# A change to a kernel

A Trainium2 kernel in raw Bass. Each change is traced through the code before it is run; then its result is given, and at the end why.

## The inputs

From the reference program:

~~~python
kernel_name = 'mk_prb_d1_jaxref_r8_cb12b9'
~~~

The reference program's inputs, by name, type and shape:

~~~text
L0_attn_x: float32 [2, 1024, 128]
L0_attn_wq: float32 [128, 1024]
L0_attn_wk_down: float32 [128, 64]
L0_attn_wv_down: float32 [128, 64]
L0_attn_wk_up: float32 [32, 128]
L0_attn_wv_up: float32 [32, 128]
L0_attn_wo: float32 [1024, 128]
L0_ffn_Wqkv: float32 [6, 128, 3072]
L0_ffn_q_scale: float32 [6, 64]
L0_ffn_k_scale: float32 [6, 64]
L0_ffn_Wo: float32 [6, 1024, 128]
L0_ffn_ln_g: float32 [6, 128]
L0_ffn_ln_b: float32 [6, 128]
L0_ffn_W1: float32 [6, 128, 682]
L0_ffn_b1: float32 [6, 682]
L0_ffn_W2: float32 [6, 341, 128]
L0_ffn_b2: float32 [6, 128]
~~~

## The kernel

This version passes the check below. Parts that the changes do not touch are left out, as marked.

~~~python
from contextlib import ExitStack
import numpy as np
import concourse.bass as bass
from concourse import mybir
F32 = mybir.dt.float32
F32R = mybir.dt.float32r
BF16 = mybir.dt.bfloat16
ALU = mybir.AluOpType
ACT = mybir.ActivationFunctionType
AXX = mybir.AxisListType.X
AXXY = mybir.AxisListType.XY
P = 128
B, T, D = 2, 1024, 128
# ... lines 14 to 18 left out
DEPTH, LH, LD, WIN = 6, 16, 64, 32
HALF = LD // 2
HD = LH * LD
NP = LH // 2
NW = P // WIN
QK_SCALE = 8.0
FF = int(D * 4 * 2 / 3)
FJ = [(0, 128), (128, 128), (256, FF - 256)]
CH = 512
# ... lines 28 to 34 stand in the diff
KB = 6
NQ = 4
STEPS_OF_LAYER = TILES
LAST_TILE = DEPTH * TILES - 1
STEPS = DEPTH * TILES + 5
LOOPED = DEPTH * NC - 2
NSTEP = B * KV * (NT // 2) * REP
# ... lines 42 to 47 stand in the diff
SPANS = ((DEPTH * NC - 2, 0, CH), (DEPTH * NC - 1, 0, 2 * P), (DEPTH * NC - 1, 2 * P, CH))
SPAN_GATES = ((0, 1, 7), (1, 2, 3), (2, 3, 7))
SPAN_VALUES = ((4, 5, 0), (4, 5, 0), (4, 5, 0))
SPAN_DOWN = (7, 1, 6)
def shape_constants():
    c = np.zeros((P, C_N), np.float32)
    i = np.arange(P)
    c[:, C_ID:C_ID + P] = np.eye(P)
    c[:, C_1] = 1.0
# ... lines 57 to 65 stand in the diff
    t = np.arange(T, dtype=f)
    freqs = t[:, None] * inv_freq[None, :]
    base = (half + f(0.4 * LD)) / f(1.4 * LD)
    power = (t - f(T // 2)) / f(WIN // 2)
    scale = np.power(base[None, :], power[:, None])
    cos, sin = np.cos(freqs), np.sin(freqs)
# ... lines 72 to 74 left out
    tabs = np.concatenate(tabs, axis=1).astype(f).reshape(NT, P, 4 * LD).transpose(1, 0, 2)
    return c, np.ascontiguousarray(tabs)
def build(nc, x, wqT, wkd4, wvd, wkuT, wvuT, wo, wqk, wvo, w1, w2, par, sca, cst_d, tab_d, out):
    ctx = ExitStack()
    with ctx:
        def sb(name, shape, dtype=F32):
            return ctx.enter_context(nc.sbuf_tensor(name, shape, dtype))
        def sem(name):
            return ctx.enter_context(nc.semaphore(name))
        cst = sb("cst", [P, C_N])
        parv = sb("parv", [P, 2, V_N])
        b1p = sb("b1p", [P, 6])
        sca_s = sb("sca_s", [P, 4 * LD])
        tabs = sb("tabs", [P, NT, 4 * LD])
        qkH = sb("qkH", [P, 2, HD], F32R)
        qkL = sb("qkL", [P, 2, HD], F32R)
        qkraw = sb("qkraw", [P, 2, HD])
        w1w = sb("w1w", [P, B * T], F32R)
        W1H, W1L = w1w[:, 0:2 * FF], w1w[:, 2 * FF:4 * FF]
        W1 = sb("W1", [P, 2 * FF])
        W2 = sb("W2", [P, 2, 3, D])
        xsH = sb("xsH", [P, B, T + 1], F32R)
        xsL = sb("xsL", [P, B, T + 1], F32R)
        xs = sb("xs", [P, B, T + 1])
        xnw = sb("xnw", [P, 3 * CH], F32R)
        quarters = [xnw[:, CH * i:CH * (i + 1)] for i in range(3)] + [w1w[:, 4 * FF:4 * FF + CH]]
        xnH, xnL = quarters[0:2], quarters[2:4]
        MH = sb("MH", [P, NQ, NQ, D], F32R)
        gq2 = sb("gq2", [P, 2, T], F32R)
        ML = gq2.rearrange("p z t -> p (z t)").rearrange("p (q m n) -> p q m n", q=NQ, m=NQ)
        vst = sb("vst", [P, 2, 2 * CH])
        gK = [quarters[0:2], quarters[2:4]]
        gQ = [a.rearrange("p q m n -> p (q m n)")[:, T * z:T * (z + 1)] for a in (MH, ML) for z in range(2)]
        stH, stL = (w1w[:, CH * z:CH * (z + 1)] for z in range(2))
        staged = [(stH, stL), tuple(quarters[2:4])]
# ... lines 110 to 116 stand in the diff
        small = sb("small", [P, 512])
        gmx = small[:, 0:3]
        gsum = [small[:, 16 + 8 * z:24 + 8 * z] for z in range(2)]
        grec = [small[:, 32 + 8 * z:40 + 8 * z] for z in range(2)]
        rs = small[:, 64:64 + 7 * 33].rearrange("p (k n) -> p k n", k=7)
        rin = small[:, 370:436].rearrange("p (i n) -> p i n", i=2)
# ... lines 123 to 129 left out
        lns = sb("lns", [P, 2, D])
        lnx = sb("lnx", [P, D])
        zrow = sb("zrow", [1, D // 2])
        arena = sb("arena", [P, 19456])
        kT = arena[:, 0:NP * KB * WIN].rearrange("p (k t) -> p k t", k=NP)
        qT = arena[:, 1536:2560].rearrange("p (k t) -> p k t", k=NP)
        kc, ks, qc, qs = (arena[:, 2560 + HD * i:2560 + HD * (i + 1)] for i in range(4))
        sqk, sqq = (arena[:, 6656 + HD * i:6656 + HD * (i + 1)] for i in range(2))
        ptile = arena[:, 8704:9728].rearrange("p (k t) -> p k t", k=NP)
        gl = [arena[:, 9728 + CH * j:9728 + CH * (j + 1)] for j in range(3)]
        vw = arena[:, 11264:11264 + RV * HD].rearrange("p (s n) -> p s n", s=RV)
        WVO = arena[:, 17408:19456].rearrange("p (z k n) -> p z k n", z=2, k=NP)
# ... lines 142 to 147 left out
        def block_of(k, b):
            n = NW * k + b
# ... lines 150 to 165 left out
        WVO0 = qkraw.rearrange("p z (k n) -> p z k n", k=NP)
        raw = [tabs[:, o:o + 2, :].rearrange("p a n -> p (a n)") for o in (4, 6)]
        banks = ctx.enter_context(nc.psum_tensor("banks", [P, 8 * 512], F32))
        def bk(i):
            return banks[:, 512 * i:512 * i + 512]
        def two(i):
            return banks[:, 512 * i:512 * i + 1024]
        def halves(i):
            return two(i).rearrange("p (o k t) -> p k o t", o=2, k=NP)
        s = {}
        for n in ("gw_mm ln_xT wvo_mm gL_mm gS_mm gA_mm gB_mm gC_mm gK_mm gQ_mm gV_mm gX_mm gy_mm go_mm "
                  "gw_cp x_init wvo_cp gK_up gQ_up graw va_cp gL_exp gS_exp gA_cp grc_cp "
                  "st_bn st_ag st_eps ln_x0 rs_0 gK_lo gQ_lo gL_max gS_max gB_cp gC_cp grec gy_n g_add "
# ... lines 179 to 185 stand in the diff
            s[n] = sem(n)
        c_in, qk_in, wvo_in, w1_in, sca_in, tab_in = (
            sem(n) for n in ("c_in", "qk_in", "wvo_in", "w1_in", "sca_in", "tab_in"))
        w2_in = [sem("w2_in0"), sem("w2_in1")]
        par_in = [sem("par_in0"), sem("par_in1")]
# ... lines 191 to 198 left out
        def half_of_probs(a):
            p = prob[:, LAST_TILE % 2, :].rearrange("p (z h c) -> p z h c", z=2, h=LH)[:, :, NP * a:NP * (a + 1), :]
            d = den[:, NP * a:NP * (a + 1)].rearrange("p (z h c) -> p z h c", z=1, c=1).to_broadcast([P, 2, NP, WIN])
            return p, d
        block = ctx.enter_context(nc.Block())
        def tile_at(G):
            return divmod(G % TILES, NT)
        def is_tile(G):
            return 0 <= G <= LAST_TILE
# ... lines 208 to 228 left out
        def scores_long(t):
            return two(2 * (t % 2))
# ... lines 231 to 239 left out
        for it in range(B * KV - 1):
            for at, unit in ((6, ("K", it + 1, 0)), (8, ("K", it + 1, 1)), (10, ("Q", it + 1, 0)), (13, ("Q", it + 1, 1))):
                extras[NT // 2 * REP * it + at] = [unit]
# ... lines 243 to 245 left out
        def bank_of(unit):
            if unit in extras[-1][2:4]:
                return 2 + unit[2] if unit[0] == "Q" else 2
            return 4 + units.index(unit) % 2
        def vacated(unit):
            u = units.index(unit) - 2
# ... lines 252 to 257 left out
        def _(sp):
# ... lines 259 to 265 left out
            sp.dma_start(cst[:, :], cst_d).then_inc(c_in, 16)
# ... lines 267 to 340 left out
            def place_values(k, g):
                if k <= LAST_TILE:
                    sp.wait_ge(s[f"v_cp{g}"], k + 1)
                    after(sp, "o_mm", k - 1)
                    for q in range(2 * g, 2 * g + 2):
                        for w in range(NW):
                            sp.dma_start(block_of(k, w)[WIN * q:WIN * (q + 1), :], vst[WIN * w:WIN * (w + 1), g, CH * (q % 2):CH * (q % 2 + 1)])\
# ... lines 348 to 380 left out
            for c in range(NC):
                sp.wait_ge(s["fin_add"], c + 1)
                tiles = slice(4 * c, 4 * c + 4 if c < NC - 1 else TILES - 2)
# ... lines 384 to 388 left out
        def _(pool):
            pool.memset(xs[:, :, 0:1], 0.0).then_inc(s["zeroed"], 1)
            pool.memset(zrow[:, :], 0.0).then_inc(s["zeroed"], 1)
            def rounded(w, wH, name):
                one = cst[:, C_1:C_1 + 1].to_broadcast([P, w.shape[-1]])
                pool.tensor_tensor(wH, w, one, ALU.mult).then_inc(s[name], 1)
            def scale_table(l, n, count):
                pool.wait_ge(tab_in, 16 * (1 + n // (NT // 2)) if l == 0 else 32 + 16 * (NT * (l - 1) + n + 1))
                pool.wait_ge(sca_in, 16 * l + 16)
                pool.tensor_tensor(tabs[:, n, :], tabs[:, n, :], sca_s[:, :], ALU.mult).then_inc(s["tab"], 1)
            def lower_shifted(c):
                b, t0 = divmod((c % NC) * CH, T)
                pool.wait_ge(s["xs_H"], c + 1)
                pool.tensor_tensor(xsL[:, b, t0:t0 + CH], xs[:, b, t0:t0 + CH], xsH[:, b, t0:t0 + CH], ALU.subtract)\
                    .then_inc(s["xs_L"], 1)
            def normalised(n, name):
                pool.tensor_scalar(Xt[:, n, :], res[:, n, :], gag[:, n, 0:1], rs[:, 2, n:n + 1], ALU.subtract, ALU.mult).then_inc(s[name], 1)
# ... lines 406 to 409 left out
            rounded(ident, identR, "gmask")
            rounded(caus, causR, "gmask")
            def newton(x, h, y, q, count):
                pool.tensor_scalar(h, x, -0.5, None, ALU.mult).then_inc(s["rs_1"], 1)
                pool.tensor_scalar(y.bitcast(mybir.dt.int32), x.bitcast(mybir.dt.int32), -0.5, float(0x5F3759DF),
                                   ALU.mult, ALU.add).then_inc(s["rs_1"], 1)
                for k in range(3):
                    pool.wait_ge(s["rs_1"], count + 4 * k + 2)
                    pool.tensor_tensor(q, y, y, ALU.mult).then_inc(s["rs_1"], 1)
                    pool.wait_ge(s["rs_1"], count + 4 * k + 3)
                    pool.tensor_tensor(q, q, h, ALU.mult).then_inc(s["rs_1"], 1)
# ... lines 421 to 423 left out
                    pool.tensor_tensor(y, y, q, ALU.mult).then_inc(s["rs_1"], 1)
# ... lines 425 to 429 left out
            def shifted(c):
# ... lines 431 to 433 left out
                pool.tensor_copy(xs[0:64, b, t0:t0 + CH], x[0:64, :]).then_inc(s["xs"], 1)
                pool.wait_ge(s["zeroed"], 2)
                pool.wait_ge(s["xs"], 2 * c + 1)
                pool.tensor_copy(xs[64:128, b, t0 + 1:t0 + 1 + CH], x[64:128, :]).then_inc(s["xs"], 1)
                pool.wait_ge(s["xs"], 2 * c + 2)
            def upper_first(c):
                b, t0 = divmod(c * CH, T)
                pool.wait_ge(s["xs"], 2 * c + 2)
                rounded(xs[:, b, t0:t0 + CH], xsH[:, b, t0:t0 + CH], "xs_H")
            def lower_weights(l, z, nameH, nameL):
                pool.wait_ge(s[nameH], l + 1)
                pool.tensor_tensor(qkL[:, z, :], qkraw[:, z, :], qkH[:, z, :], ALU.subtract).then_inc(s[nameL], 1)
            for n in range(NT // 2):
                scale_table(0, n, n + 1)
            pool.wait_ge(qk_in, 16)
            for z, (upper, lower) in enumerate((("wk_H", "wk_L"), ("wq_H", "wq_L"))):
# ... lines 450 to 455 stand in the diff
                    for h in range(REP):
                        pool.wait_ge(gQ_in[h], 128)
                k = gK[it % 2][z]
                rounded(raw[0], k, "gK_up")
                pool.wait_ge(s["gK_up"], 2 * it + z + 1)
                pool.tensor_tensor(k[64:128, :], raw[0][64:128, :], k[64:128, :], ALU.subtract).then_inc(s["gK_lo"], 1)
                pool.wait_ge(s["gK_lo"], 2 * it + z + 1)
            def split_queries(it, z):
# ... lines 464 to 466 left out
                rounded(raw[1], stH, "gQ_up")
# ... lines 468 to 482 left out
            pool.memset(kT[:, :, (KB - 1) * WIN:KB * WIN], 0.0).then_inc(s["look"], 1)
            pool.wait_ge(s["ones"], 2)
            def heads(a):
                return a.rearrange("p (h k) -> p h k", h=LH)
            def over(a, k):
                return a.rearrange("p (h o) -> p h o", o=1).to_broadcast([P, LH, k])
# ... lines 489 to 492 left out
            def scale_probs(k):
                if is_tile(k) and k < LAST_TILE:
                    pool.wait_ge(s["s_inv"], k + 1)
                    p = prob[:, k % 2, :].rearrange("p (z h c) -> p z h c", z=2, h=LH)
                    d = den[:, :].rearrange("p (z h c) -> p z h c", z=1, c=1).to_broadcast([P, 2, LH, WIN])
                    pool.tensor_tensor(p, p, d, ALU.mult).then_inc(s["p_nrm"], 1)
# ... lines 499 to 506 left out
            def clear_lookback(k):
                if is_tile(k) and k > 0 and k % NT == 0:
                    at = (NW * k - 1) % KB * WIN
                    pool.wait_ge(s["s_mm"], k)
                    pool.memset(kT[:, :, at:at + WIN], 0.0).then_inc(s["look"], 1)
            def row_shifts(k):
                if is_tile(k):
                    pool.wait_ge(s["rk"], k + 5)
                    pool.tensor_scalar(nmr[:, k % 2:k % 2 + 1], ag[:, k % 2, 0:1], rs[:, 4, 32:33], -1.0, ALU.mult, ALU.mult)\
                        .then_inc(s["row_mr"], 1)
            def seeds(k):
                if 0 <= k <= LAST_TILE + 1:
# ... lines 519 to 525 left out
                    pool.tensor_scalar(rs[:, 1, :].bitcast(mybir.dt.int32), rs[:, 0, :].bitcast(mybir.dt.int32), -0.5,
                                       float(0x5F3759DF), ALU.mult, ALU.add).then_inc(s["r_y0"], 1)
                    pool.wait_ge(s["r_y0"], k + 1)
                    pool.tensor_tensor(rs[:, 2, :], rs[:, 1, :], rs[:, 1, :], ALU.mult).then_inc(s["r_q"], 1)
                    after(pool, "y_ln", k)
                    pool.wait_ge(s["r_q"], k + 1)
                    pool.tensor_tensor(rs[:, 3, :], rs[:, 2, :], rs[:, 0, :], ALU.mult).then_inc(s["r_r"], 1)
            def refine(k):
                if 0 <= k <= LAST_TILE + 1:
                    pool.wait_ge(s["y_exp"], k + 1)
                    after(pool, "q_nrm", min(k, LAST_TILE + 1))
                    after(pool, "ln_x", min(k - 4, LAST_TILE))
                    pool.tensor_tensor(rs[:, 4, :], rs[:, 1, :], rs[:, 6, :], ALU.mult).then_inc(s["rk"], 1)
            def scale_keys(k):
                if is_tile(k):
                    pool.wait_ge(s["rk"], k + 1)
                    pool.wait_ge(s["k_add"], k + 1)
                    pool.tensor_tensor(heads(kc), heads(kc), over(rs[:, 4, 0:LH], LD), ALU.mult).then_inc(s["k_nrm"], 1)
            def scale_queries(k):
                if is_tile(k):
                    pool.wait_ge(s["rk"], k + 1)
                    pool.wait_ge(s["q_add"], k + 1)
                    pool.tensor_tensor(heads(qc), heads(qc), over(rs[:, 4, LH:2 * LH], LD), ALU.mult).then_inc(s["q_nrm"], 1)
# ... lines 549 to 553 left out
            def next_key_weights(k):
                if is_tile(k) and k % TILES == TILES - 1 and k < LAST_TILE:
                    lower_weights(k // TILES + 1, 0, "wk_H", "wk_L")
            def next_query_weights(k):
                if is_tile(k) and k % TILES == TILES - 1 and k < LAST_TILE:
                    lower_weights(k // TILES + 1, 1, "wq_H", "wq_L")
# ... lines 560 to 583 left out
            pool.tensor_tensor(p, p, d, ALU.mult).then_inc(s["p_nrm"], 1)
# ... lines 585 to 587 left out
            pool.tensor_scalar(lnx[:, :], lns[:, 1, :], ag_end[0][:, 0:1], newt1[:, 2, 0:1], ALU.subtract, ALU.mult).then_inc(s["ln_x"], 1)
# ... lines 589 to 592 left out
        def _(act):
            act.preload_act_table_set("natural_log_exp_and_others")
            act.wait_ge(s["gw_mm"], 1)
            act.activation(gqw, bk(6)[:, 0:KV * P].rearrange("p (k n) -> p k n", k=KV), ACT.Copy, scale=G_SCALE).then_inc(s["gw_cp"], 1)
            def columns_in(g4, bank):
                b, t0 = divmod(4 * g4, NT)
                act.activation(X[:, b, P * t0:P * (t0 + 4)], bk(bank), ACT.Copy).then_inc(s["x_init"], 1)
# ... lines 600 to 602 left out
            def unit_out(unit):
                kind, n, z = unit
                bank = bank_of(unit)
                if kind == "K":
                    act.wait_ge(s["gK_mm"], 2 * n + z + 1)
                    if n == 0:
                        act.activation(gK[0][z], bk(bank), ACT.Copy).then_inc(s["gK_up"], 1)
                    else:
                        after(act, "gK_lo", 2 * n + z)
                        act.activation(raw[0], bk(bank), ACT.Copy).then_inc(s["graw"], 1)
                if kind == "Q":
                    act.wait_ge(s["gQ_mm"], 2 * n + z + 1)
                    if n == 0:
                        act.activation(staged[z][0], bk(bank), ACT.Copy).then_inc(s["gQ_up"], 1)
                    else:
                        after(act, "gQ_lo", 2 * n + z)
                        act.activation(raw[1], bk(bank), ACT.Copy).then_inc(s["graw"], 1)
                if kind == "V":
                    act.wait_ge(s["gV_mm"], n + 1)
                    act.activation(gva[:, NT * n:NT * (n + 1), :], bk(bank).rearrange("p (t n) -> p t n", t=NT), ACT.Copy).then_inc(s["va_cp"], 1)
# ... lines 623 to 625 left out
            for unit in extras[-1]:
                unit_out(unit)
# ... lines 628 to 634 left out
            def folded_outputs():
                act.wait_ge(s["wvo_mm"], 2)
                act.activation(gvo, bk(7)[:, 0:2 * D].rearrange("p (k n) -> p k n", k=KV), ACT.Copy).then_inc(s["wvo_cp"], 1)
            def shifted(c, x):
                b, t0 = divmod((c % NC) * CH, T)
                act.activation(xs[0:64, b, t0:t0 + CH], x[0:64, :], ACT.Copy).then_inc(s["xs"], 1)
                act.activation(xs[64:128, b, t0 + 1:t0 + 1 + CH], x[64:128, :], ACT.Copy).then_inc(s["xs"], 1)
            def upper_shifted(c):
                b, t0 = divmod((c % NC) * CH, T)
                act.wait_ge(s["xs"], 2 * c + 2)
                act.activation(xsH[:, b, t0:t0 + CH], xs[:, b, t0:t0 + CH], ACT.Copy).then_inc(s["xs_H"], 1)
            def upper_weights(l, z, name):
                act.wait_ge(qk_in, 16 * l + 16)
                act.activation(qkH[:, z, :], qkraw[:, z, :], ACT.Copy).then_inc(s[name], 1)
# ... lines 649 to 662 left out
            def last_blocks(t):
# ... lines 664 to 666 left out
                act.activation(gptL[t // REP % 2][:, h, 4:4 + nb, :], bk(bank_of(("B", t, 0)))[:, 0:P * nb].rearrange("p (k t) -> p k t", k=nb),
                               ACT.Copy).then_inc(s["gB_cp"], 1)
            def short_blocks(t):
# ... lines 670 to 672 left out
                act.activation(gptS[t // REP % 2][:, h, 0:nb, :], bk(bank_of(("C", t, 0)))[:, 0:P * nb].rearrange("p (k t) -> p k t", k=nb),
                               ACT.Copy).then_inc(s["gC_cp"], 1)
            def inverses(q):
                act.wait_ge(s["gy_mm"], q + 1)
                after(act, "gy_n", q)
                act.activation(grc, bk(7)[:, 2 * P:4 * P], ACT.Copy).then_inc(s["grc_cp"], 1)
            def long_steps():
                exp_long(0)
                exp_short(0)
                for t in range(NSTEP):
# ... lines 683 to 692 left out
                    for unit in extras.get(t, []):
                        unit_out(unit)
# ... lines 695 to 698 left out
            def square_keys(k):
                if is_tile(k):
                    act.wait_ge(s["k_mm"], k + 1)
                    after(act, "k_ss", k)
                    act.activation(sqk, two(0), ACT.Square).then_inc(s["k_sq"], 1)
            def next_key_upper(k):
                if is_tile(k) and k % TILES == TILES - 1 and k < LAST_TILE:
                    act.wait_ge(s["k_mm"], k + 1)
                    upper_weights(k // TILES + 1, 0, "wk_H")
            def square_queries(k):
                if is_tile(k):
                    act.wait_ge(s["q_mm"], k + 1)
                    after(act, "q_ss", k)
                    act.activation(sqq, two(0), ACT.Square).then_inc(s["q_sq"], 1)
            def next_query_upper(k):
                if is_tile(k) and k % TILES == TILES - 1 and k < LAST_TILE:
                    act.wait_ge(s["q_mm"], k + 1)
                    upper_weights(k // TILES + 1, 1, "wq_H")
            def copy_keys(k):
                if is_tile(k):
                    act.wait_ge(s["kT_mm"], k + 1)
                    after(act, "s_mm", k)
                    first = NW * k % KB // 2
                    at = kT.rearrange("p k (o t) -> p k o t", t=2 * WIN)
                    at = at[:, :, 2::-2, :] if first == 2 else at[:, :, first:first + 2, :]
                    act.activation(at, halves(2), ACT.Copy).then_inc(s["kT_cp"], 1)
            def copy_queries_T(k):
                if is_tile(k):
                    act.wait_ge(s["qT_mm"], k + 1)
                    after(act, "s_mm", k)
                    act.activation(qT.rearrange("p k (o t) -> p k o t", o=2), halves(2), ACT.Copy).then_inc(s["qT_cp"], 1)
            def copy_probs(k):
                if is_tile(k):
                    act.wait_ge(s["pt_mm"], k + 1)
                    after(act, "o_mm", k)
                    act.activation(ptile.rearrange("p k (o t) -> p k o t", o=2), halves(2), ACT.Copy).then_inc(s["pt_cp"], 1)
            def copy_values(k, g):
                act.wait_ge(s[f"v_mm{g}"], k + 1)
                if k:
                    act.wait_ge(v_in[g], P * k)
                act.activation(vst[:, g, :], two(V_BANK), ACT.Copy).then_inc(s[f"v_cp{g}"], 1)
            def copy_values_lower(k):
                if is_tile(k):
                    copy_values(k, 0)
# ... lines 743 to 754 stand in the diff
                               two(2).rearrange("p (o q n) -> p o q n", o=2, q=NQ), ACT.Copy).then_inc(s["M_H"], 1)
            def next_folded_lower(k):
                if is_tile(k) and k % TILES == TILES - 1 and k < LAST_TILE:
                    folded_upper(k // TILES + 1, 0)
            def next_folded_upper(k):
                if is_tile(k) and k % TILES == TILES - 1 and k < LAST_TILE:
                    folded_upper(k // TILES + 1, 1)
            def exponentials(k):
                if is_tile(k):
                    act.wait_ge(s["s_sub"], k + 1)
                    act.activation(prob[:, k % 2, :], prob[:, k % 2, :], ACT.Exp).then_inc(s["s_exp"], 1)
# ... lines 766 to 769 left out
            def copy_columns(k, bank=6):
                if is_tile(k):
# ... lines 772 to 774 left out
                    act.activation(xnH[f][:, at:at + P], bk(bank)[:, 0:P], ACT.Copy).then_inc(s["xn_H"], 1)
# ... lines 776 to 781 left out
            def roots(k):
                if 0 <= k <= LAST_TILE + 1:
                    act.wait_ge(s["r_r"], k + 1)
                    after(act, "rk", k)
                    act.activation(rs[:, 5, :], rs[:, 3, :], ACT.Ln).then_inc(s["y_ln"], 1)
                    act.wait_ge(s["y_ln"], k + 1)
                    act.activation(rs[:, 6, :], rs[:, 5, :], ACT.Exp, scale=-0.5).then_inc(s["y_exp"], 1)
# ... lines 789 to 798 left out
            def upper_w1(l):
# ... lines 800 to 803 left out
                act.activation(W1H[:, :], W1[:, :], ACT.Copy, scale=parv[:, l % 2, V_G:V_G + 1]).then_inc(s["w1_H"], 1)
# ... lines 805 to 826 left out
            def end_exponentials():
                act.wait_ge(s["s_sub"], LAST_TILE + 1)
                for z in range(2):
                    p, _ = half_of_probs(z)
                    act.activation(p, p, ACT.Exp).then_inc(s["s_exp"], 1)
            def end_columns():
                f = LAST_TILE // 4 % 2
                act.wait_ge(s["ln_xT"], 3)
                act.activation(xnH[f][:, 2 * P:4 * P], bk(6)[:, 0:2 * P], ACT.Copy).then_inc(s["x_init"], 1)
            for G in range(LAST_TILE + 2):
# ... lines 837 to 842 left out
                copy_keys(G - 1)
                gelu(chunk_at(G, 10), 2)
                exponentials(G - 2)
                copy_values_lower(G - 1)
                copy_columns(G - 5)
                square_queries(G)
# ... lines 849 to 855 stand in the diff
                next_query_upper(G)
                gelu(chunk_at(G, 9), 0)
                next_w1_upper(ahead_at(G, 11))
                next_folded_upper(G - 1)
            normalise_rows(LAST_TILE - 3)
            end_rows()
# ... lines 862 to 876 left out
        def _(dve):
            dve.memset(arena[:, 0:P + CH], 1.0).then_inc(s["idle"], 1)
            def rsqrt(w, n, name, count):
                x, h, y, q = (w[:, k, 0:n] for k in range(4))
                dve.tensor_scalar(h, x, -0.5, None, ALU.mult).then_inc(s[name], 1)
                dve.tensor_scalar(y.bitcast(mybir.dt.int32), x.bitcast(mybir.dt.int32), -0.5, float(0x5F3759DF),
                                  ALU.mult, ALU.add).then_inc(s[name], 1)
                for k in range(3):
                    dve.wait_ge(s[name], count + 3 * k + 2)
                    dve.tensor_tensor(q, y, y, ALU.mult).then_inc(s[name], 1)
                    dve.wait_ge(s[name], count + 3 * k + 3)
                    dve.tensor_tensor(q, q, h, ALU.mult).then_inc(s[name], 1)
                    dve.wait_ge(s[name], count + 3 * k + 4)
                    dve.scalar_tensor_tensor(y, q, 1.5, y, ALU.add, ALU.mult).then_inc(s[name], 1)
# ... lines 891 to 913 left out
            for t in range(POOL_ROWS):
                dve.tensor_scalar(Xt[:, t, :], res[:, t, :], gag[:, t, 0:1], rs[:, 2, t:t + 1], ALU.subtract, ALU.mult)\
# ... lines 916 to 941 left out
            def scale_outputs(q):
                dve.wait_ge(s["grc_cp"], q + 1)
                dve.tensor_tensor(gy, bk(7)[:, 0:2 * P], grc, ALU.mult).then_inc(s["gy_n"], 1)
# ... lines 945 to 969 left out
            def heads(a):
                return a.rearrange("p (h k) -> p h k", h=LH)
            def swapped(a):
                return a.rearrange("p (h z k) -> p h z k", h=LH, z=2)[:, :, ::-1, :]
            def table(n, k):
                return tabs[:, n, LD * k:LD * (k + 1)].rearrange("p (o k) -> p o k", o=1).to_broadcast([P, LH, LD])
            def table2(n, k):
                return tabs[:, n, LD * k:LD * (k + 1)].rearrange("p (o z k) -> p o z k", o=1, z=2)\
                    .to_broadcast([P, LH, 2, HALF])
            def cosine(k, c, kind, sq_, done, transposed):
# ... lines 980 to 983 left out
                dve.tensor_tensor(heads(c), heads(two(0)), table(k % NT, kind), ALU.mult).then_inc(s[done], 1)
            def sine(k, w, kind, sq_, done, added):
                dve.wait_ge(s[sq_], k + 1)
                after(dve, added, k)
                dve.tensor_tensor(w.rearrange("p (h z k) -> p h z k", h=LH, z=2), swapped(two(0)), table2(k % NT, kind + 1),
                                  ALU.mult).then_inc(s[done], 1)
# ... lines 990 to 1001 left out
            def sum_keys(k):
                if is_tile(k):
                    dve.wait_ge(s["k_sq"], k + 1)
                    after(dve, "r_cl", k - 1)
                    dve.reduce_sum(rin[:, k % 2, 0:LH], heads(sqk), AXX).then_inc(s["k_ss"], 1)
            def sum_queries(k):
                if is_tile(k):
                    dve.wait_ge(s["q_sq"], k + 1)
                    after(dve, "r_cl", k - 1)
                    dve.reduce_sum(rin[:, k % 2, LH:2 * LH], heads(sqq), AXX).then_inc(s["q_ss"], 1)
            def denominators(k):
                if is_tile(k):
                    dve.wait_ge(s["s_exp"], k + 1)
                    after(dve, "p_nrm", k)
                    dve.reduce_sum(den[:, :], prob[:, k % 2, :].rearrange("p (z h c) -> p h z c", z=2, h=LH), AXXY).then_inc(s["s_sum"], 1)
# ... lines 1017 to 1022 left out
            def maxima(k):
                if is_tile(k):
                    dve.wait_ge(s["s_mm"], k + 1)
                    dve.reduce_max(nmax[:, :], two(4).rearrange("p (h k) -> p h k", h=LH), AXX).then_inc(s["s_max"], 1)
# ... lines 1027 to 1034 left out
            def lower_columns(k, bank=6):
                if is_tile(k):
                    at, f = k % 4 * P, k // 4 % 2
                    dve.wait_ge(s["xn_H"], k + 1)
                    dve.tensor_tensor(xnL[f][:, at:at + P], bk(bank)[:, 0:P], xnH[f][:, at:at + P], ALU.subtract).then_inc(s["xn_L"], 1)
            def folded_lower(l, r):
                dve.wait_ge(s["M_H"], 2 * l + r + 1)
                m = [a.rearrange("p q (o r) n -> p o q r n", r=2)[:, :, :, r, :] for a in (MH, ML)]
                dve.tensor_tensor(m[1], two(2).rearrange("p (o q n) -> p o q n", o=2, q=NQ), m[0], ALU.subtract).then_inc(s["M_L"], 1)
# ... lines 1044 to 1060 left out
            def w1_lower(l):
                dve.wait_ge(s["w1_H"], l + 1)
                dve.scalar_tensor_tensor(W1L[:, :], W1[:, :], parv[:, l % 2, V_G:V_G + 1], W1H[:, :], ALU.mult,
                                         ALU.subtract).then_inc(s["w1_L"], 1)
            def gated(c, j):
                if c is not None:
# ... lines 1067 to 1070 left out
                    dve.scalar_tensor_tensor(gl[j][0:m, :], bk(VALUE_BANK[j])[0:m, :], b1p[0:m, j:j + 1], gl[j][0:m, :],
                                             ALU.add, ALU.mult).then_inc(s[f"h{j}"], 1)
# ... lines 1073 to 1087 left out
            dve.wait_ge(s["xs"], 2 * NC)
# ... lines 1089 to 1094 left out
            def span_gated(n, j):
# ... lines 1096 to 1099 left out
                dve.scalar_tensor_tensor(gl[j][0:m, c0:c1], bk(SPAN_VALUES[n][j])[0:m, 0:c1 - c0], b1p[0:m, j:j + 1], gl[j][0:m, c0:c1],
                                         ALU.add, ALU.mult).then_inc(s[f"h{j}"], 1)
            def end_denominators():
                after(dve, "p_nrm", LAST_TILE)
                for z in range(2):
                    p, d = half_of_probs(z)
                    n = den[:, NP * z:NP * (z + 1)]
                    dve.wait_ge(s["s_exp"], LAST_TILE + 1 + z)
# ... lines 1108 to 1111 left out
                dve.tensor_tensor(p, p, d, ALU.mult).then_inc(s["p_half"], 1)
# ... lines 1113 to 1171 left out
            for z, row in enumerate((lns[:, 0, :], row_end)):
                dve.tensor_scalar(lnx2[:, z, :], row, ag_end[1 + z][:, 0:1], newt2[:, 2, z:z + 1], ALU.subtract, ALU.mult).then_inc(s["ln_x0"], 1)
# ... lines 1174 to 1182 left out
        def _(pe):
            def mm(o, l, r, start=True, stop=True):
                return pe.matmul(o, l, r, start=start, stop=stop)
# ... lines 1186 to 1205 left out
            def unit_in(unit):
                kind, n, z = unit
                o = bk(bank_of(unit))
                if vacated(unit):
                    pe.wait_ge(s[vacated(unit)[0]], vacated(unit)[1])
                b, kv = divmod(n, KV)
                if kind == "K":
                    pe.wait_ge(lat_k, 16)
                    pe.wait_ge(s["x_init"], 2 * b + z + 1)
                    mm(o, gwkd[:, kv, :], X[:, b, CH * z:CH * (z + 1)]).then_inc(s["gK_mm"], 1)
                if kind == "Q":
                    pe.wait_ge(s["gw_cp"], 1)
                    pe.wait_ge(s["x_init"], 2 * b + 2)
                    mm(o, gqw[:, kv, :], half_columns(b, z)).then_inc(s["gQ_mm"], 1)
# ... lines 1220 to 1225 left out
                if kind == "X":
                    pe.wait_ge(s["ln_x1"], 4 * (n - 2) + 4)
                    input_columns(n, bank_of(unit)).then_inc(s["gX_mm"], 1)
# ... lines 1229 to 1232 left out
            def claim(*which):
                for name, n in sorted({freed[i] for i in which if i in freed}):
                    pe.wait_ge(s[name], n)
# ... lines 1236 to 1286 left out
            def score_long(t):
# ... lines 1288 to 1290 left out
                if t == 0:
                    pe.wait_ge(s["gmask"], 2)
# ... lines 1293 to 1304 left out
            def turn(unit, src, nb):
                o = bk(bank_of(unit))
                pe.wait_ge(s[vacated(unit)[0]], vacated(unit)[1])
# ... lines 1308 to 1318 left out
            def weighed(q, i, gpt, at, blocks):
                b, kv = divmod(q // (NT // 2), KV)
                ins = None
                for kb in blocks:
                    for h in range(REP):
                        ins = mm(bk(7)[LAT * h:LAT * (h + 1), at:at + P], gva[:, NT * b + kb, LAT * kv:LAT * (kv + 1)], gpt[:, h, kb, :],
                                 kb == 0, kb == i)
                return ins
            def inverse_rows(q):
# ... lines 1328 to 1331 left out
                for z in range(2):
                    for h in range(REP):
                        r = grec[q % 2][:, REP * z + h:REP * z + h + 1].to_broadcast([P, LAT])
                        mm(bk(7)[LAT * h:LAT * (h + 1), P * (2 + z):P * (3 + z)], r, ident)
            def weigh_long(q, part):
                i = NT - 1 - q % (NT // 2)
                if part == 0:
# ... lines 1339 to 1341 left out
                if part == 1:
                    pe.wait_ge(s["gB_cp"], REP * q + REP)
                lo, hi = ((0, 3), (3, 6), (6, NT))[part]
# ... lines 1345 to 1349 left out
            def project_rows(q):
                kv = q // (NT // 2) % KV
                pe.wait_ge(s["gy_n"], q + 1)
                for z in range(2):
                    ins = mm(bk(7)[:, D * (1 - z):D * (2 - z)], gy[:, P * z:P * (z + 1)], gvo[:, kv, :])
# ... lines 1355 to 1358 left out
            for kv in range(KV):
                for h in range(REP):
                    ins = mm(bk(7)[32 * h:32 * h + 32, D * kv:D * kv + D], gwvu, gwo[:, kv * REP + h, :])
# ... lines 1362 to 1364 left out
            for t in range(NSTEP):
# ... lines 1366 to 1381 left out
                for unit in extras.get(t, []):
                    unit_in(unit)
# ... lines 1384 to 1389 left out
            for part in range(3):
                weigh_long(PAIRS - 1, part)
# ... lines 1392 to 1396 left out
            def transposes(src):
                claim(2, 3)
                for k in range(NP):
                    for o in range(2):
                        r = slice(64 * o, 64 * o + 64)
                        ins = pe.transpose(bk(2 + o)[:, 64 * k:64 * (k + 1)], src[r, P * k:P * (k + 1)], ident[r, r])
                return ins
            def project_queries_first(k):
                if is_tile(k):
                    pe.wait_ge(s["wq_L"], k // TILES + 1)
                    claim(0, 1)
# ... lines 1408 to 1412 left out
            def transpose_keys(k):
                if is_tile(k):
                    pe.wait_ge(s["k_nrm"], k + 1)
                    transposes(kc).then_inc(s["kT_mm"], 1)
                    freed[2] = freed[3] = ("kT_cp", k + 1)
            def transpose_queries(k):
                if is_tile(k):
                    pe.wait_ge(s["q_nrm"], k + 1)
                    transposes(qc).then_inc(s["qT_mm"], 1)
                    freed[2] = freed[3] = ("qT_cp", k + 1)
            def transpose_probs(k):
                if is_tile(k):
# ... lines 1425 to 1428 left out
                    freed[2] = freed[3] = ("pt_cp", k + 1)
            def key_pair(r, j, n):
                n = n % KB
                if n + 1 < KB:
                    return kT[r, j, WIN * n:WIN * (n + 2)]
                return kT[r, j, :].rearrange("p (b t) -> p b t", b=KB)[:, KB - 1::1 - KB, :]
            def scored(k, part):
                for j in range(2 * part, 2 * part + 2):
                    for w in range(NW):
                        for o in range(2):
                            r = slice(64 * o, 64 * o + 64)
                            ins = pe.matmul(bk(4 + o)[WIN * w:WIN * (w + 1), 64 * j:64 * (j + 1)],
# ... lines 1441 to 1452 stand in the diff
                if is_tile(k):
                    scored(k, 1)
            def scores_c(k):
                if is_tile(k):
                    scored(k, 2)
            def scores_d(k):
                if is_tile(k):
                    scored(k, 3).then_inc(s["s_mm"], 1)
            def values(k, g):
                b, i = tile_at(k)
                pe.wait_ge(s["xs_L"], k // 4 + 1)
                pe.wait_ge(s["M_L"], 2 * (k // TILES) + 2)
                claim(V_BANK, V_BANK + 1)
                xH, xL = xsH[:, b, P * i:P * (i + 1)], xsL[:, b, P * i:P * (i + 1)]
                for z in range(2):
                    mH, mL = (a[:, 2 * g + z, :, :].rearrange("p m n -> p (m n)") for a in (MH, ML))
                    mm(bk(V_BANK + z), xH, mH, True, False)
                    mm(bk(V_BANK + z), xH, mL, False, False)
                    ins = mm(bk(V_BANK + z), xL, mH, False, True)
# ... lines 1472 to 1479 left out
            def weigh(k):
                if is_tile(k):
                    pe.wait_ge(s["pt_cp"], k + 1)
# ... lines 1483 to 1485 left out
                    claim(PV_BANK)
                    for z in range(2):
                        for m in range(NQ):
                            for w in range(NW):
                                ins = pe.matmul(bk(PV_BANK)[WIN * w:WIN * (w + 1), 0:D], ptile[:, NQ * z + m, WIN * w:WIN * (w + 1)],
# ... lines 1491 to 1500 left out
            def ln_columns(k, bank=6):
                if is_tile(k):
                    pe.wait_ge(s["ln_x"], k + 1)
                    claim(bank)
                    pe.transpose(bk(bank)[:, 0:P], lnx[:, :], ident).then_inc(s["lnB_mm"], 1)
                    freed[bank] = ("xn_L", k + 1)
            def up(c, j, at, name):
# ... lines 1508 to 1511 left out
                claim(i)
                mm(bk(i)[0:m, :], W1H[:, at:at + m], xnH[f], True, False)
                mm(bk(i)[0:m, :], W1L[:, at:at + m], xnH[f], False, False)
                mm(bk(i)[0:m, :], W1H[:, at:at + m], xnL[f], False, True).then_inc(s[name], 1)
# ... lines 1516 to 1523 left out
            def down(c, tiles):
                for t in tiles:
                    for j in range(3):
                        m = FJ[j][1] + (j == 2)
                        ins = mm(bk(DN_BANK)[:, P * t:P * (t + 1)], gl[j][0:m, P * t:P * (t + 1)], W2[0:m, c // NC % 2, j, :], j == 0, j == 2)
                return ins
            def down_first(c):
                if c is not None:
# ... lines 1532 to 1534 left out
                    claim(DN_BANK)
# ... lines 1536 to 1543 left out
            def layer_columns(c):
                if c is not None and c < (DEPTH - 1) * NC:
                    pe.wait_ge(s["x_new"], c + 1)
                    claim(XT_BANK)
# ... lines 1548 to 1550 left out
                    freed[XT_BANK] = ("xs", 2 * (c + NC) + 2)
            def span_up(n, at, j):
# ... lines 1553 to 1555 left out
                w = slice(at + j0, at + j0 + m)
                pe.wait_ge(s["xn_L"], 4 * c + c1 // P)
                claim(i)
                mm(bk(i)[0:m, 0:c1 - c0], W1H[:, w], xnH[f][:, c0:c1], True, False)
                mm(bk(i)[0:m, 0:c1 - c0], W1L[:, w], xnH[f][:, c0:c1], False, False)
                return mm(bk(i)[0:m, 0:c1 - c0], W1H[:, w], xnL[f][:, c0:c1], False, True)
# ... lines 1562 to 1567 left out
            def span_down(n):
# ... lines 1569 to 1571 left out
                claim(SPAN_DOWN[n])
# ... lines 1573 to 1649 left out
def kernel(L0_attn_x, L0_attn_wq, L0_attn_wk_down, L0_attn_wv_down, L0_attn_wk_up, L0_attn_wv_up, L0_attn_wo,
# ... lines 1651 to 1669 left out
    cst, tabs = shape_constants()
# ... lines 1671 to 1697 left out
~~~

## The check

Each version is built for the chip and then run in the instruction-level simulator with its race detector on. The run must end, and the outputs must be finite and agree with the reference within bounds. A version can fail by a data race, a semaphore race, a deadlock, NaN or inf, wrong values, a read of memory that it has not written, or a refusal by the build. The simulator fills memory that was never written with NaN and refuses most reads of bytes that still belong to an earlier tile.

## Change 1, to the kernel above

~~~diff
--- before.py
+++ after.py
@@ -28,7 +28,7 @@
 NC = B * T // CH
 NEG = -1.0e30
 C_SH, C_ID, C_LAST, C_CAUS, C_1, C_MASK = 0, 1, 128, 160, 288, 289
-C_N = C_MASK + 2 * 64
+C_N = C_MASK + 64
 (V_G, V_B, V_B1A, V_B1G) = 0, 1, 2, 5
 V_N = 8
 RV = 6
@@ -42,6 +42,7 @@
 PAIRS = B * KV * (NT // 2)
 PAIRS_OF_BATCH = KV * (NT // 2)
 POOL_ROWS = 5
+MASK_PARTS = 2 + 1 + 3 * NW
 PV_BANK, V_BANK, XT_BANK, DN_BANK = 6, 4, 7, 7
 GATE_BANK, VALUE_BANK = (6, 7, 7), (6, 7, 6)
 LAST_GELU = 2
@@ -57,9 +58,8 @@
     c[:, C_CAUS:C_CAUS + P] = np.where(i[None, :] <= i[:, None], 0.0, NEG)
     r, k = i[:, None] % WIN, np.arange(2 * WIN)[None, :]
     inside = (k >= r) & (k <= r + WIN)
-    first = inside & ((i[:, None] >= WIN) | (k >= WIN))
-    c[:, C_MASK:C_MASK + 64] = np.where(first, 0.0, NEG)
-    c[:, C_MASK + 64:C_MASK + 128] = np.where(inside, 0.0, NEG)
+    no_lookback = inside & (k >= WIN)
+    c[:, C_MASK:C_MASK + 64] = np.where(np.where(i[:, None] // WIN % 2 == 0, inside, no_lookback), 0.0, NEG)
     f = np.float32
     half = np.arange(0, LD, 2, dtype=f)
     inv_freq = f(1.0) / np.power(f(10000.0), half / f(LD))
@@ -110,7 +110,8 @@
         identR, causR = (w1w[:, 2 * CH + P * z:2 * CH + P * (z + 1)] for z in range(2))
         ident = cst[:, C_ID:C_ID + P]
         caus = cst[:, C_CAUS:C_CAUS + P]
-        masks = [cst[:, C_MASK + 64 * z:C_MASK + 64 * z + 64] for z in range(2)]
+        maskR = sb("maskR", [P, 2 * WIN], F32R)
+        pickR = sb("pickR", [P, 2, NW, WIN], F32R)
         Xt = sb("Xt", [P, TILES, D])
         res = sb("res", [P, TILES, D])
         prob = sb("prob", [P, 2, LH * 64])
@@ -179,7 +180,7 @@
                   "zeroed gmask ln_x1 idle rs_1 ln_x2 p_half t_sh").split():
             s[n] = sem(n)
         for n in ("k_mm q_mm kT_mm qT_mm s_mm pt_mm o_mm lnB_mm g_mm0 g_mm1 g_mm2 a_mm0 a_mm1 a_mm2 f_mm M_mm b1_mm v_mm0 v_mm1 xT_mm "
-                  "k_sq q_sq kT_cp qT_cp s_exp pt_cp xn_H y_ln y_exp gl0 gl1 gl2 xs xs_H wk_H wq_H w1_H M_H M_L v_cp0 v_cp1 s_msk "
+                  "k_sq q_sq kT_cp qT_cp s_exp pt_cp xn_H y_ln y_exp gl0 gl1 gl2 xs xs_H wk_H wq_H w1_H M_H M_L v_cp0 v_cp1 "
                   "s_sum s_inv k_c k_s k_ss q_c q_s q_ss r_cl r_y0 r_q r_r s_max s_sub ln_x ln_bn ln_ag ln_eps "
                   "x1 h0 h1 h2 x_new b1 fin_add ones "
                   "p_nrm k_add q_add look rk k_nrm q_nrm row_mr xn_L tab xs_L wk_L wq_L w1_L vw_0").split():
@@ -450,6 +451,23 @@
                 rounded(qkraw[:, z, :], qkH[:, z, :], upper)
                 lower_weights(0, z, upper, lower)
             pool.wait_ge(s["wq_L"], 1)
+            def picked_rows():
+                rounded(cst[:, C_MASK:C_MASK + 2 * WIN], maskR[:, :], "gmask")
+                for part in range(NW):
+                    r = slice(WIN * part, WIN * (part + 1))
+                    one = cst[r, C_1:C_1 + 1].rearrange("p (w c) -> p w c", w=1).to_broadcast([WIN, NW, WIN])
+                    unit = cst[r, C_ID + WIN * part:C_ID + WIN * (part + 1)].rearrange("p (w c) -> p w c", w=1)
+                    none = cst[r, C_ID + WIN * (part ^ 1):C_ID + WIN * ((part ^ 1) + 1)].rearrange("p (w c) -> p w c", w=1)
+                    rest, start = (unit, none) if part % 2 == 0 else (none, unit)
+                    pool.wait_ge(s["gmask"], 3 + 3 * part)
+                    pool.tensor_tensor(pickR[r, 0, :, :], rest.to_broadcast([WIN, NW, WIN]), one, ALU.mult).then_inc(s["gmask"], 1)
+                    pool.wait_ge(s["gmask"], 4 + 3 * part)
+                    pool.tensor_tensor(pickR[r, 1, 0:1, :], start, one[:, 0:1, :], ALU.mult).then_inc(s["gmask"], 1)
+                    pool.wait_ge(s["gmask"], 5 + 3 * part)
+                    pool.tensor_tensor(pickR[r, 1, 1:NW, :], rest.to_broadcast([WIN, NW - 1, WIN]), one[:, 1:NW, :], ALU.mult)\
+                        .then_inc(s["gmask"], 1)
+                pool.wait_ge(s["gmask"], MASK_PARTS)
+            picked_rows()
             def split_keys(it, z):
                 pool.wait_ge(s["graw"], 4 * it + z - 3)
                 if it == 1 and z == 0:
@@ -743,12 +761,6 @@
             def copy_values_upper(k):
                 if is_tile(k):
                     copy_values(k, 1)
-            def mask_scores(k):
-                if is_tile(k):
-                    mask = masks[0 if tile_at(k)[1] == 0 else 1].rearrange("p (e k) -> p e k", e=1).to_broadcast([P, LH, 64])
-                    act.wait_ge(s["v_cp0"], k + 1)
-                    act.wait_ge(s["v_cp1"], k + 1)
-                    act.activation(two(4).rearrange("p (h k) -> p h k", h=LH), mask, ACT.Copy).then_inc(s["s_msk"], 1)
             def folded_upper(l, r):
                 act.wait_ge(s["M_mm"], 2 * l + r + 1)
                 act.activation(MH.rearrange("p q (o r) n -> p o q r n", r=2)[:, :, :, r, :],
@@ -849,7 +861,6 @@
                 copy_queries_T(G - 1)
                 copy_values_upper(G - 1)
                 next_folded_lower(G - 1)
-                mask_scores(G - 1)
                 roots(G)
                 gelu(chunk_at(G, 9), 1)
                 copy_probs(G - 2)
@@ -1441,12 +1452,20 @@
                                             qT[r, j, WIN * w:WIN * (w + 1)], key_pair(r, j, NW * k + w - 1),
                                             start=False, stop=True, skip_group_check=True)
                 return ins
+            def masked(k):
+                first = 1 if tile_at(k)[1] == 0 else 0
+                pe.wait_ge(s["gmask"], MASK_PARTS)
+                claim(4, 5)
+                for o in range(2):
+                    r = slice(64 * o, 64 * o + 64)
+                    mask = maskR[r, :].rearrange("p (e k) -> p e k", e=1).to_broadcast([64, NP, 2 * WIN])
+                    mm(bk(4 + o).rearrange("p (j k) -> p j k", j=NP), pickR[r, first, :, :].rearrange("p w c -> p (w c)"), mask)
             def scores_a(k):
                 if is_tile(k):
                     pe.wait_ge(s["kT_cp"], k + 1)
                     pe.wait_ge(s["qT_cp"], k + 1)
-                    pe.wait_ge(s["s_msk"], k + 1)
                     pe.wait_ge(s["look"], k // NT + 1)
+                    masked(k)
                     scored(k, 0)
                     freed[4] = freed[5] = ("s_sub", k + 1)
             def scores_b(k):
~~~

### Trace

1. The hunks in order.
- `C_N` becomes 289 + 64 = 353.
- `MASK_PARTS` = 2 + 1 + 12 = 15.
- The host table holds one 64-column mask that alternates per 32 rows.
- `masks` goes; `maskR` [128, 64] and `pickR` [128, 2, 4, 32] arrive, both F32R.
- Semaphore `s_msk` goes.
- Pool gains `picked_rows`, which increments `gmask`.
- ACT loses `mask_scores` and its call.
- PE gains `masked(k)` into banks 4 and 5, called from `scores_a`, whose wait on `s_msk` goes.

2. Space. Printed allocations in bytes per partition:
- cst 1412, parv 64, b1p 24, sca_s 1024, tabs 8192: 10716.
- qkH, qkL, qkraw: +24576 = 35292. w1w +8192 = 43484. W1 (682 floats) +2728 = 46212. W2 +3072 = 49284.
- xsH, xsL, xs: +24600 = 73884. xnw +6144 = 80028. MH, gq2, vst: +24576 = 104604.
- maskR 256 and pickR 1024: 105884. Xt, res, prob: +24576 = 130460.
- small 2048, lns 1024, lnx 512, zrow 256: 134300. arena +77824 = 212124.

The Trainium skill's SBUF page leaves about 208 KiB. The printed sum leaves roughly 700 bytes. Rounding each tensor to 32 bytes would add roughly 130. Net growth is 1280 − 256 = 1024 bytes. Whether left-out lines allocate more cannot be seen, so a small risk stays here, but the visible total fits.

3. Mask values. Is the single table equal to the old pair? Old `first` was `inside` with k ≥ 32 required for rows below 32, and `inside` depends only on i % 32. The new table puts `inside` in row groups 0 and 2, and `no_lookback` in groups 1 and 3. Every needed row exists in each 64-row half.

4. `pickR` by hand. Part 0: `unit` is columns 1..32 of cst on rows 0..31, an identity. `none` is columns 33..64 on those rows, zeros. `rest` = unit, `start` = none. Part 1 (rows 32..63): `unit` is columns 33..64, an identity; `part ^ 1` = 0 gives columns 1..32, zeros; `rest` = none, `start` = unit. Part 3: `unit` is columns 97..128, still inside the identity that ends before column 129. Column 128 is also `C_LAST`, which is the identity's last column.

With selector 0, each output row 32w + c takes row c of part 0, which is `inside`. With selector 1, w = 0 takes row c of part 1, `no_lookback`, and w = 1..3 take part 0. Parts 2 and 3 do the same for o = 1. `first = 1 if tile_at(k)[1] == 0` selects the restricted pattern at tiles 0, 8, 16 and so on, where the old code took `masks[0]`.

5. Written coverage. `pickR[r, 0]`, `pickR[r, 1, 0:1]` and `pickR[r, 1, 1:NW]` over four row groups cover all 128 × 256 elements. Shapes: [32,4,32], [32,1,32] and [32,3,32]; the sources are [32,1,32] broadcast in the middle dimension, and `one` is sliced to match. The partition starts are 0, 32, 64 and 96. All operands are SBUF, so Pool may use them. Nothing in PE's reads of these tensors precedes a write.

6. `gmask` counts. Ident and caus give 2 and the mask 3. Part 0 waits 3, 4, 5 and ends at 6; part 1 waits from 6; part 3 waits 12, 13, 14 and ends at 15. `MASK_PARTS` is 15. Could extra increments satisfy `pe.wait_ge(s["gmask"], 2)` in `score_long` wrongly? The third increment belongs to a later Pool instruction, after `wait_ge(s["wq_L"], 1)`. The GPSIMD page warns that cores do not wait for each other between instructions, though its queue is FIFO per core and an instruction completes only when all eight cores are done; each core finishes its ident and caus shares before its mask share, so count 3 cannot precede them. From 3 upward every increment is chained by a wait. PE's wait for 15 is the total of the printed increments, so it covers all of them.

7. Does `cst` arrive before Pool reads it? `rounded(ident, identR, "gmask")` earlier on the same queue already reads the one tensor loaded by the single DMA on `c_in`; the wait itself is in left-out lines before it.

8. The PE operands. `pickR[r, first]` is [64, 128]; the moving mask is [64, 8, 64] with step 0 in the middle, 512 columns; the output is 512 fp32, exactly one bank. Both operands are F32R, written by Pool into F32R tensors. Both start at partition 64·o. Precision: 1 × −1e30 rounded plus zeros; 0 × −1e30 is a zero, not NaN. Allowed positions get exactly 0.

9. Accumulation. `mm` defaults to start=True over 128 partitions, so bits are cleared and then set for all four quadrants and 512 columns. `scored` then uses `start=False` on `bk(4 + o)`, adding to the mask. No later start in these banks comes before `s_mm`. Row groups: mask and scores of bank 4 both use rows 0..63, and bank 5 uses 64..127, so two row tiles never share a bank. The TensorE page says matmuls start and complete in program order. The later scored calls carry `skip_group_check=True`.

10. Removed waits. `mask_scores` waited `v_cp0` and `v_cp1` at k + 1 before banks 4 and 5 were overwritten. Is the copy of the values still protected? `values` issues `claim(V_BANK, V_BANK + 1)` on the same banks; its `freed` assignment is in left-out lines. The old PE wait on `s_msk` needed both value groups of tile k already issued, or it would have hung, so `values(k, 1)` precedes `scores_a(k)`. `claim(4, 5)` then waits for whatever the value evacuation recorded, and `values(k, 1)` already had to claim past group 0's copy. That same entry is what keeps one value group from overwriting the other.

11. Other side of the banks. `freed[4] = freed[5] = ("s_sub", k + 1)` is still set after `masked`, so the next `values` waits for DVE's subtraction. `maxima` waits `s_mm` k + 1, raised on the last scored matmul, after both masks. ACT no longer writes banks 4 and 5 here, removing one collision party.

12. Transitive order lost through `s_msk`. PE used to learn that ACT had passed `copy_queries_T` and `next_folded_lower`. The former is waited directly by `qT_cp`; the latter's banks 2 and 3 are guarded by `claim(2, 3)` in `transposes`, and its MH result through `M_L` in `values`. No printed reader leaned on `s_msk` otherwise.

13. Hang check. PE waits at `masked` for Pool's setup, which needs only Pool's earlier work, and for ACT's value copies, which need earlier PE matmuls. ACT waits for nothing new. There is no cycle at k = 0, at a middle tile or at 95.

14. Weighing. The riskiest new access is the start=True write into banks 4 and 5 while ACT may still read values; `claim(4, 5)` closes it. Residual risks are the tight SBUF total and unseen lines. No fault follows from the printed code, so the version is expected to pass.

Verdict before the run: it passes the check (chance of passing: 83 in 100).

### Result

The version passed the check. It also gave the right result on a Trainium2 chip.

## Why change 1 passed

A near version failed with a data race:

~~~text
RaceCondition: Serialization hazard (Pool instruction with Q7 core 2 reading SBUF partitions 32-47 then Pool instruction with Q7 core 0 reading SBUF partitions 32-47): the earlier instruction is Pool instruction #43 and engine Pool is only synchronized with Pool instructions through #42 when the current instruction issues; two Q7 cores both reading, or both writing, the same 16 SBUF partitions at the same time can corrupt data and hang the Pool engine (seen on trn2 hardware). Make the Pool engine wait for the earlier instruction's completion before it issues the current one.
Earlier instruction:
[cut]
~~~

From that version to this one:

~~~diff
--- before.py
+++ after.py
@@ -460,8 +460,12 @@
                     none = cst[r, C_ID + WIN * (part ^ 1):C_ID + WIN * ((part ^ 1) + 1)].rearrange("p (w c) -> p w c", w=1)
                     rest, start = (unit, none) if part % 2 == 0 else (none, unit)
+                    pool.wait_ge(s["gmask"], 3 + 3 * part)
                     pool.tensor_tensor(pickR[r, 0, :, :], rest.to_broadcast([WIN, NW, WIN]), one, ALU.mult).then_inc(s["gmask"], 1)
+                    pool.wait_ge(s["gmask"], 4 + 3 * part)
                     pool.tensor_tensor(pickR[r, 1, 0:1, :], start, one[:, 0:1, :], ALU.mult).then_inc(s["gmask"], 1)
+                    pool.wait_ge(s["gmask"], 5 + 3 * part)
                     pool.tensor_tensor(pickR[r, 1, 1:NW, :], rest.to_broadcast([WIN, NW - 1, WIN]), one[:, 1:NW, :], ALU.mult)\
                         .then_inc(s["gmask"], 1)
+                pool.wait_ge(s["gmask"], MASK_PARTS)
             picked_rows()
             def split_keys(it, z):
~~~

The likeliest place to break was Pool's new `picked_rows`. `rounded(cst[:, C_MASK:C_MASK + 2 * WIN], maskR[:, :], "gmask")` starts at partition 0, so its core 2 serves partitions 32-47. The part 1 products start at partition 32, so there core 0 serves 32-47. Both read `cst`. Pool's queue order does not order two different Q7 cores, as the Trainium skill's GPSIMD page says. The message adds the deciding rule: two cores both reading the same 16 partitions is itself a hazard, even with no data dependence.

The near version had no waits inside the loop. The message puts core 2 of instruction #43 against core 0 of a later one. The earlier one is likely the `maskR` rounding, since part 0 spans only cores 0 and 1.

Here `pool.wait_ge(s["gmask"], 3 + 3 * part)` waits for 6 before part 1: ident, caus, mask and the three part 0 products. That includes the 128-row instruction. The waits for 9 and 12 do the same before parts 2 and 3. `pool.wait_ge(s["gmask"], MASK_PARTS)` waits for 15 before any later Pool instruction with another start, such as a full-height one after part 3's start of 96.

On PE, `claim(4, 5)` precedes the mask matmuls, and `scored` accumulates with `start=False`.

The trace in hindsight. The forecast was right. Step 6 comes nearest to the decision: it counts the waits 3, 4, 5 up to 14 and the total of 15, all of which recount correctly. It uses them for semaphore counts and never asks which core serves a partition when the start changes from 0 to 32, 64 or 96. Step 14 therefore names the write into banks 4 and 5 as riskiest and leaves the hazard of the near version unexamined. Step 2's sum of 212124 bytes recounts, and the result settles its doubt about space. Steps 2, 7 and 10 rested on left-out lines: other allocations, the wait on `c_in`, and the `freed` entry after `values`.

To carry over. When a change adds Pool instructions whose operands start at different partitions, map the Q7 cores from each start and check that a completion wait separates any two instructions in which different cores touch the same 16 partitions, even if both only read.
